# A change to a kernel

A Trainium2 kernel in Tile. Each change is traced through the code before it is run; then its result is given, and at the end why.

## The inputs

From the reference program:

~~~python
kernel_name = 'mk_gnn_preln_d1_gnn_r16_673c24'
~~~

The reference program's inputs, by name, type and shape:

~~~text
x: float32 [1024, 512]
src: int32 [16384]
dst: int32 [16384]
L0_gnn_cond: float32 [16, 256, 512]
L0_gnn_bn_w: float32 [512]
L0_gnn_bn_b: float32 [512]
L0_gnn_gcn_in_w: float32 [512, 512]
L0_gnn_gcn_in_b: float32 [512]
L0_gnn_gcn_out_w: float32 [512, 512]
L0_gnn_gcn_out_b: float32 [512]
L0_gnn_Wq: float32 [4, 512, 512]
L0_gnn_Wk: float32 [4, 512, 512]
L0_gnn_Wv: float32 [4, 512, 512]
L0_gnn_Wo: float32 [4, 512, 512]
L0_gnn_ln2_w: float32 [4, 512]
L0_gnn_ln2_b: float32 [4, 512]
L0_gnn_ln3_w: float32 [4, 512]
L0_gnn_ln3_b: float32 [4, 512]
L0_gnn_geglu_w: float32 [4, 512, 4096]
L0_gnn_geglu_b: float32 [4, 4096]
L0_gnn_ffo_w: float32 [4, 2048, 512]
L0_gnn_ffo_b: float32 [4, 512]
~~~

## The kernel

This version passes the check below. Parts that the changes do not touch are left out, as marked.

~~~python
from contextlib import ExitStack, contextmanager, nullcontext
import concourse.bass as bass
import concourse.tile as tile
from concourse import mybir
from concourse.masks import make_identity
from concourse._compat import with_exitstack
F32 = mybir.dt.float32
F16 = mybir.dt.float16
BF16 = mybir.dt.bfloat16
F32R = mybir.dt.float32r
I32 = mybir.dt.int32
AF = mybir.ActivationFunctionType
OP = mybir.AluOpType
AX = mybir.AxisListType
P = 128
EPS = 1e-5
RSQRT_SEED = float(0x5F3759DF)
TINY = 2.0 ** -12
INWARD = 1.0 - 2.0 ** -13
# ... lines 20 to 46 left out
):
    nc = tc.nc
    pin = tc.keep_in_program_order
    N, D = x.shape
    E = src.shape[0]
    BS, M, DC = cond.shape
    L = Wq.shape[0]
    DFF = ffo_w.shape[1]
    H = 8
    DH = D // H
    NB = N // P
    KC = D // P
    HP = H // 2
    ET = E // P
    NPG = N // BS
    NG = NB
    R = DFF // D
    MB = M // P
    assert (D, DC, DH, NPG) == (512, 512, 64, 64) and M == 256
    const = ctx.enter_context(tc.tile_pool(name="const", bufs=1))
    slots = ctx.enter_context(tc.tile_pool(name="slots", bufs=36))
    work = ctx.enter_context(tc.tile_pool(name="work", bufs=10))
    hpool = ctx.enter_context(tc.tile_pool(name="hpool", bufs=1))
    rows = ctx.enter_context(tc.tile_pool(name="rows", bufs=1))
    small = ctx.enter_context(tc.tile_pool(name="small", bufs=4))
    dram = ctx.enter_context(tc.tile_pool(name="dram", bufs=1, space=bass.MemoryType.DRAM))
    psum = ctx.enter_context(tc.tile_pool(name="psum", bufs=8, space=bass.MemoryType.PSUM))
    @contextmanager
    def waiting_for(ins, engine):
        traced = nc.cur_bb.bb.instructions
        n = len(traced)
        yield
        for i in traced[n:]:
            if i.engine == engine:
                tc.add_manual_dep(i, ins.ins.name, mybir.DependencyInfo(
                    mybir.DependencyClass.Sync, mybir.DependencyReason.DATA))
    @contextmanager
    def in_order(engine):
        traced = nc.cur_bb.bb.instructions
        n = len(traced)
        before = next((i for i in reversed(traced) if i.engine == engine), None)
        yield
        for i in traced[n:]:
            if i.engine == engine:
                if before is not None:
                    tc.add_manual_dep(i, before.name, mybir.DependencyInfo(
                        mybir.DependencyClass.NoSync, mybir.DependencyReason.DATA))
                before = i
    def bank(name):
        return psum.tile([P, 512], F32, tag="bank", name=name)
    def t512(name, dtype=F32):
        return work.tile([P, 512], dtype, tag="t512", name=name)
    def slot(name):
        return slots.tile([P, 2, 512], F32, tag="slot", name=name)
    def slots_of(n, name):
        return [slot(f"{name}_{i}") for i in range(n)]
    def load_w(w2d, name):
        w = slots_of(2, name)
        for i in range(2):
            load_w.last = nc.sync.dma_start(
                w[i], w2d[2 * i * P:2 * (i + 1) * P, :].rearrange("(k p) f -> p k f", p=P)
            )
        return w
    def load_row(vec, offset, name, t=None):
        t = rows.tile([P, D], F32, tag="row", name=name) if t is None else t
# ... lines 112 to 142 left out
    def moments(xts, name, kept=None):
# ... lines 144 to 149 left out
    def scaled(xts, mv, rstd, name, to=None):
# ... lines 151 to 159 left out
    def transposed(t, name, each=lambda ins: ins):
        pt = bank(f"tr_{name}")
        for k in range(4):
            transposed.last = each(nc.tensor.transpose(pt[:, k * P:(k + 1) * P],
# ... lines 164 to 169 left out
    cols = const.tile([P, 4 * L * KC + 2 * KC], F32, name="cols")
    gcols = const.tile([P, L * 2 * DFF // P], F32, name="gcols")
    dinv = const.tile([P, NB], F32, name="dinv")
    x_mean = const.tile([P, 2, NB], F32, name="x_mean")
    x_root, x_shift = (const.tile([P, NB], F32, name=n) for n in ("x_root", "x_shift"))
    c_dram = dram.tile([NB, P, NB, P], F32, name="c_dram")
    dinv_dram = dram.tile([NB, P], F32, name="dinv_dram")
    left_dram = dram.tile([NB, P, N], F32, name="left_dram")
    LN2W, LN2B, LN3W, LN3B = (i * L * KC for i in range(4))
    BNW = 4 * L * KC
    BNB = BNW + KC
    hall = hpool.tile([P, NB, D], F32, name="hall")
# ... lines 182 to 187 stand in the diff
        t.tensor_tensor(t2, b22, t1, OP.subtract)
        return (t_last or t).tensor_tensor(t4, b21, t2, OP.subtract)
    def sums_of_a(t, a11, a12, a21, a22, s1, s2, s4):
        t.tensor_tensor(s1, a21, a22, OP.add)
        t.tensor_tensor(a21, a11, a21, OP.subtract)
        t.tensor_tensor(s2, s1, a11, OP.subtract)
        return t.tensor_tensor(s4, a12, s2, OP.subtract)
    def halves_of(t):
        return t.rearrange("p (a b) -> p a b", a=2)
    def turn_cond(g, by=(0, 1), each=lambda ins: ins):
        t = slots_of(2, f"ct_0_{g}")
        for i, ctile in enumerate(raw_conds.pop(g)):
            pt = four(transposed(ctile, f"cond_{g}_{i}", each))
            for k in range(2):
# ... lines 202 to 204 left out
                else:
                    nc.scalar.copy(to, of)
# ... lines 207 to 219 left out
    def load_cond(l, g):
        if g < NG:
            raw_x[l, g] = slots_of(2, f"ct_{l}_{g}")
            for k in range(2):
                nc.sync.dma_start(raw_x[l, g][k].rearrange("p a b -> p (a b)"),
                                  cond_dram[g][:, 1024 * k:1024 * (k + 1)])
    left = None
    def blocks_of_w(w):
        return [w[k][:, :, d * M:(d + 1) * M] for d in range(2) for k in range(2)]
    def multiply(to, left, right, cols_of, start, each=lambda ins: ins):
        for n, (l0, l1, r0, r1) in enumerate(cols_of):
            at = to if len(cols_of) == 1 else to[:, n * (r1 - r0):(n + 1) * (r1 - r0)]
            for k in range(2):
                each(nc.tensor.matmul(at, left[:, k, l0:l1], right[:, k, r0:r1],
                                      start=start and n == 0 and k == 0,
                                      stop=n == len(cols_of) - 1 and k == 1,
# ... lines 236 to 246 stand in the diff
        return parts
    def right_parts(x, name, room=None):
        parts = [slots_of(len(x), f"{n}_{name}") for n in ("bh", "bl", "bs")]
        for i, (h, l, s, x) in enumerate(zip(*parts, x)):
            nc.scalar.mul(twelve_bits(h), x, INWARD / TINY)
            for k in range(2):
                hk, lk, sk = (t[:, k, :] for t in (h, l, s))
                nc.vector.scalar_tensor_tensor(twelve_bits(l)[:, k, :], x[:, k, :], 1.0 / TINY, hk,
                                               OP.mult, OP.subtract)
                if room:
                    more = room(f"{name}_{i}_{k}")
                    nc.scalar.mul(more, hk, TINY)
                    nc.gpsimd.tensor_tensor(twelve_bits(s)[:, k, :], lk, more, OP.subtract)
                else:
                    right_parts.last = nc.vector.scalar_tensor_tensor(
                        twelve_bits(s)[:, k, :], hk, -TINY, lk, OP.mult, OP.add)
        return parts
    def split_cond(l, g):
        if g < NG:
            if l == 0:
                save_cond(g)
            conds[g] = left_parts(raw_x.pop((l, g)), f"c_{l}_{g}")
    conds = {}
    def plain(to, left, c, right, of=range(KC)):
# ... lines 271 to 273 left out
    class Twelve:
        def __init__(self, name, left, c, right, to, by):
            self.name, self.left, self.c, self.right = name, left, c, right
            self.to, self.by = to, by
        def multiply(self, which, start, stop):
            left, right = self.left[which], self.right[which]
            for k in range(KC):
                pin(nc.tensor.matmul(self.bank,
# ... lines 282 to 285 left out
                                     skip_group_check=True))
# ... lines 287 to 313 left out
    def keys(l, g, wk, n=0, by=(0, 1)):
        to = blocks_in(kTs, g, f"kT_{l}_{g}")
        return [Twelve(f"k_{l}_{g}_{c}", wk, c, conds[g], to(c), by[c % 2]) for c in range(n, KC)]
    def values(l, g, wv, n=0, by=(0, 1)):
        to = blocks_in(vs, g, f"v_{l}_{g}")
# ... lines 319 to 322 left out
    gp = graph.enter_context(tc.tile_pool(name="graph", bufs=1))
# ... lines 324 to 328 left out
    for nb in range(NB):
        (nc.scalar if nb % 2 else nc.sync).dma_start(xb[nb], x[nb * P:(nb + 1) * P, :])
    fetch_cond(0)
    raw_wk = load_w(Wk[0], "wk_0")
    fetch_cond(1)
    w_in = load_w(gcn_in_w, "w_in")
    raw_wv = load_w(Wv[0], "wv_0")
# ... lines 336 to 343 left out
    at = 0
# ... lines 345 to 364 left out
    high = gp.tile([ET, P], F32, name="high")
# ... lines 366 to 397 left out
    (_, load_act, load_pe, load_dve, _), (unsorted,) = nc.values_load_multi_w_load_instructions(total_out, min_val=0,
                                                                   max_val=2 * P)
# ... lines 400 to 407 left out
    for nb, xn in enumerate(scaled(xb, mean, root, "x", xb)):
# ... lines 409 to 437 left out
    def project_steps(nb, hT, w, name, emit):
        ph = bank(f"hw_{name}_{nb}")
        c0 = (nb % 4) * P
        for k in range(KC):
            nc.tensor.matmul(ph, hT[nb // 4][k // 2][:, k % 2, c0:c0 + P],
                             w[k // 2][:, k % 2, :], start=(k == 0), stop=(k == KC - 1),
                             skip_group_check=True)
# ... lines 445 to 447 left out
        for _ in project_steps(*args):
            pass
    def rows_of(name):
        pairs = slots_of(NB // 2, name)
        return [pairs[nb // 2][:, nb % 2, :] for nb in range(NB)]
# ... lines 453 to 458 left out
    sums = slot("sums")
# ... lines 460 to 462 left out
    def degrees(d, of, part):
# ... lines 464 to 467 left out
        degrees.last = nc.tensor.matmul(pdeg[:, d:d + 1], of_d, ones, start=True, stop=True,
                                        skip_group_check=True)
    def low_hot(t, name):
        hot = gp.tile([P, P], BF16, tag="low", name=name, bufs=5)
# ... lines 472 to 483 left out
    def count(t):
        if t % 8 == 0:
            lows.update(zip(range(t + 4, t + 8), low_hots(t + 4, 4)))
        low = lows.pop(t) if t in lows else low_hot(t, f"lo_{t}")
# ... lines 488 to 512 left out
    def count_any():
        pe = bank("edges_any")
        for i, of in enumerate((edges_f[:, 2, :], high)):
# ... lines 516 to 521 left out
        for quarter in range(4):
            of = [bank(f"ca_{quarter}_{s}") for s in range(4)]
            n0 = quarter * 2 * P
            for t in range(ET):
                low = low_hot(t, f"la_{quarter}_{t}")
# ... lines 527 to 556 left out
        nc.sync.dma_start(hall, bass.AP(tensor=gcn_in_b.tensor, offset=gcn_in_b.offset,
                                        ap=[[0, P], [0, NB], [1, D]]))
# ... lines 559 to 588 left out
        for _ in steps:
# ... lines 590 to 602 left out
    with waiting_for(rsqrt.first, mybir.EngineType.PE):
        begin("k1", 0, raw_wk, raw_x[0, 1])
    def of_twelve_bits(rows):
        return [t.bitcast(F32R) for t in rows]
# ... lines 607 to 617 left out
    def aggregate_turned(pa, counts, parts, sources, half, stop):
        for k in range(KC):
            for s in sources:
                for i, part in enumerate(parts):
                    nc.tensor.matmul(pa[k], part[s][:, k * P:(k + 1) * P],
# ... lines 623 to 625 left out
                                     skip_group_check=True)
# ... lines 627 to 638 left out
    parts_pool = graph.enter_context(tc.tile_pool(name="parts", bufs=NB))
    high_rows = [parts_pool.tile([P, 512], F32, tag="high", name=f"high_{nb}") for nb in range(NB)]
    parts_in = of_twelve_bits(high_rows), of_twelve_bits(rows_of("hs_low"))
    for nb in range(NB):
# ... lines 643 to 656 left out
    def turn(xn, to_halves, c0, wcol, bcol, name, by=(0, 1), each=lambda ins: ins):
# ... lines 658 to 666 left out
    def weight_sums(w, name):
        s = slots_of(2, name)
        blk = blocks_of_w(w)
        s1, s2, s4 = (halves_of(s[i // 2][:, i % 2, :]) for i in range(3))
        weight_sums.last = sums_of_a(nc.gpsimd, *blk, s1, s2, s4)
        return [blk[0], blk[1], s4, blk[3], s1, s2, blk[2]]
    def scores(l, g, qT, kT):
        c0 = (g % 4) * P
        probs = {}
        banks = [bank(f"sc_{l}_{g}_{u}") for u in range(4)]
# ... lines 677 to 702 left out
    def mix(l, g, probs, v, hooks, each=pin):
# ... lines 704 to 735 left out
        mix.last = nc.vector.tensor_copy(oT, po)
# ... lines 737 to 743 left out
    def wo_sums(wo):
        b11, b12, b21, b22 = (wo[k][:, :, d * M:(d + 1) * M] for k in range(2) for d in range(2))
        sums = four_wide("wo_sums")
        t1, t2, t3, t4 = (halves_of(sums[:, i, :]) for i in range(4))
        for to, of, less in ((t1, b12, b11), (t3, b22, b12), (t2, b22, t1), (t4, b21, t2)):
            nc.gpsimd.tensor_tensor(to, of, less, OP.subtract)
        return [b11, b21, b22, t4, t1, t2, t3]
    def pair_sums(l, g, oTs):
        n = f"{l}_{g}"
        t = nc.gpsimd
        a11, a12, a21, a22 = (halves_of(oT[:, k * M:(k + 1) * M]) for oT in oTs for k in range(2))
        s, more = acc_tile(f"os_{n}"), acc_tile(f"om_{n}")
        s1, s2, s4 = (halves_of(x) for x in (s[:, :M], s[:, M:], more[:, :M]))
# ... lines 757 to 759 left out
        pair_sums.last = t.tensor_tensor(s4, a12, s2, OP.subtract)
        return [a11, a12, s4, a22, s1, s2, a21], more[:, M:], acc_tile(f"ou_{n}")
    def attn_out_pair(g, left, p1, kept, right, ab, cd, each=lambda ins: ins):
        t = nc.gpsimd
        a, b, c, d = ab[:, :M], ab[:, M:], cd[:, :M], cd[:, M:]
        h11, h12, h21, h22 = (h[g + i][:, j * M:(j + 1) * M] for i in range(2) for j in range(2))
        def product(i, to, start):
            multiply(to, left[i], right[i], [(0, P, 0, M)], start, each)
# ... lines 768 to 770 left out
        product(6, c, True)
        nc.scalar.copy(p7, c)
        yield
        product(5, b, False)
        nc.vector.tensor_tensor(u2, b, p1, OP.add)
        t.tensor_tensor(p7, p7, u2, OP.add)
        product(4, d, False)
        nc.vector.tensor_tensor(h22, d, h22, OP.add)
        t.tensor_tensor(h22, p7, h22, OP.add)
        yield
        product(1, a, False)
        nc.vector.tensor_tensor(h11, a, h11, OP.add)
        product(3, c, False)
        nc.vector.tensor_tensor(h21, c, h21, OP.add)
        t.tensor_tensor(h21, u2, h21, OP.add)
        yield
        product(2, d, False)
        nc.vector.tensor_tensor(h12, d, h12, OP.add)
        t.tensor_tensor(h12, u2, h12, OP.add)
    def order7(blk, s1, s2, s4):
        return [blk[0], blk[1], s4, blk[3], s1, s2, blk[2]]
# ... lines 792 to 799 stand in the diff
        return order7([*wval, *wgate], *s)
    def out_weights(t, l, r, wff):
        s = slots_of(2, f"wffs_{l}_{r}")
        b11, b12, b21, b22 = (wff[k][:, :, d * M:(d + 1) * M] for k in range(2) for d in range(2))
        t1, t2, t4 = (halves_of(s[i // 2][:, i % 2, :]) for i in range(3))
        sums_of_b(t, b11, b12, b21, b22, t1, t2, t4)
        return [b11, b21, b22, t4, t1, t2, b12]
    class Quad:
        def __init__(self, l, r, c, left, right, f):
            self.n, self.c, self.f = f"{l}_{r}_{c}", c, f
            self.cv = l * 2 * DFF // P + r * KC + c
            self.left, self.right = left, right
        def product(self, i, to, start, each=lambda ins: ins):
            multiply(to, self.left[i], self.right[i],
                     [(self.c * P, (self.c + 1) * P, 0, 512)], start, each)
        def first(self):
            self.a = bank(f"ga_{self.n}")
            self.product(0, self.a, True)
            self.s1 = acc_tile(f"gs1_{self.n}")
            nc.scalar.copy(self.s1, self.a)
# ... lines 820 to 824 left out
        def rest(self, fill):
            n, bias = self.n, gcols[:, self.cv:self.cv + 1]
            b, c, d = (bank(f"{x}_{n}") for x in ("gb", "gc", "gd"))
            u2, u3 = (acc_tile(f"g{x}_{n}") for x in ("u2", "u3"))
            g0, g1 = (t512(f"{x}_{n}") for x in ("g0", "g1"))
            f0, f1 = self.f.of(self.c)
            def add(to, x, y):
                self.last = pin(nc.vector.tensor_tensor(to, x, y, OP.add))
            self.product(5, b, True, pin)
            add(u2, b, self.s1)
            fill()
            self.product(6, c, True, pin)
            add(u3, c, u2)
            fill()
            self.product(4, d, True, pin)
            add(g1, d, u3)
            self.gate(g1, n)
            fill()
            self.product(3, c, False, pin)
            add(g0, c, u2)
            self.gate(g0, n)
            fill()
            self.product(2, d, False, pin)
# ... lines 848 to 853 stand in the diff
        nc.scalar.mul(h.bitcast(F32R), x, INWARD / TINY)
        for k in range(2):
            more = t512(f"{name}_{k}")
            nc.scalar.mul(more, h[:, k, :], 1.0 + TINY)
            yield
            pin(nc.vector.scalar_tensor_tensor(s.bitcast(F32R)[:, k, :], x[:, k, :], 1.0 / TINY,
                                               more, OP.mult, OP.subtract))
    def finish_right(name, x, h):
        low = slot(name)
        for k in range(2):
            yield low
            pin(nc.vector.scalar_tensor_tensor(low.bitcast(F32R)[:, k, :], x[:, k, :], 1.0 / TINY,
                                               h[:, k, :], OP.mult, OP.subtract))
    def split_left(x, h, l, s):
        pin(nc.scalar.mul(h.bitcast(F32R), x, INWARD * TINY))
        pin(nc.vector.scalar_tensor_tensor(l.bitcast(F32R), h, -1.0 / TINY, x, OP.mult, OP.add))
        for at in range(0, x.shape[-1], 512):
            h_at, l_at, s_at = (t[:, at:at + 512] for t in (h, l, s.bitcast(F32R)))
            pin(nc.gpsimd.tensor_tensor(s_at, h_at, l_at, OP.subtract))
# ... lines 873 to 876 left out
    class Chunk:
        def __init__(self, l, r, c):
            self.n, self.c = f"{l}_{r}_{c}", c
            self.cv = l * 2 * DFF // P + r * KC + c
            self.x = [flat(slot(f"gxa_{self.n}")), t512(f"gxb_{self.n}")]
            if c % 2 == 0:
                tag = ("row", "last")[c // 2]
                Chunk.room = rows.tile([P, D], F32, tag=tag, name=f"gy_{self.n}")
            self.last = columns_of(Chunk.room)[:, c % 2]
            for k, n in enumerate((2, 1)):
                for j in range(2):
                    c0 = j * DFF + r * D + c * P
                    of = geglu_w[l][2 * k * P:2 * (k + 1) * P, c0:c0 + P]
                    nc.sync.dma_start(columns_of(self.x[k])[:, n * j],
                                      of.rearrange("(k p) f -> p k f", p=P))
            self.parts = [None, None]
        def sums(self):
            a, b = (columns_of(x) for x in self.x)
            for to, x, y, op in ((a[:, 3], a[:, 2], b[:, 1], OP.add),
                                 (a[:, 2], a[:, 0], a[:, 2], OP.subtract),
                                 (a[:, 1], a[:, 3], a[:, 0], OP.subtract),
                                 (self.last, b[:, 0], a[:, 1], OP.subtract)):
                pin(nc.gpsimd.tensor_tensor(to, x, y, op))
        def split(self, low):
            if low:
                to = [t512(f"g{n}b_{self.n}") for n in "hls"]
            else:
                to = [flat(slot(f"g{n}a_{self.n}")) for n in "hls"]
            split_left(self.x[low], *to)
            self.parts[low] = [columns_of(t.bitcast(F32R)) for t in to]
        def part(self, i, which):
            n = SPLIT.index(i)
            return self.parts[n // 4][which][:, n % 4]
        def multiply(self, i, which, to, start, stop):
            for k in range(2):
                pin(nc.tensor.matmul(to, self.part(i, which)[:, k, :],
                                     self.rights[i][which].bitcast(F32R)[:, k, :],
                                     start=start and k == 0, stop=stop and k == 1,
                                     skip_group_check=True))
# ... lines 916 to 933 left out
        def steps(self, sum_next):
            n, bias = self.n, gcols[:, self.cv:self.cv + 1]
            def add(to, x, y):
                pin(nc.vector.tensor_tensor(to, x, y, OP.add))
# ... lines 938 to 941 left out
            s1, u2, u3 = (acc_tile(f"g{x}_{n}") for x in ("s1", "u2", "u3"))
# ... lines 943 to 946 left out
            yield
# ... lines 948 to 950 left out
            self.scale_onto(1, s1)
# ... lines 952 to 955 left out
            self.scale_onto(3, u3)
            yield
            a = self.end(1)
            yield
            g0 = acc_tile(f"g0_{n}")
            self.gate(g0, self.end(3))
            for k in range(2):
                pin(nc.tensor.matmul(d, self.last[:, k, :], self.rights[2][:, k, :], start=False,
                                     stop=k == 1, skip_group_check=True))
            f0, f1 = self.f.of(self.c)
            pin(nc.vector.scalar_tensor_tensor(f0, a, bias, g0, OP.add, OP.mult))
# ... lines 967 to 1040 stand in the diff
        def __init__(self, l, c, left, right, qT):
            self.n, self.c, self.left, self.right = f"{l}_{c}", c, left, right
            self.to = blocks_of_q(qT, c)
        def product(self, i, to, start):
            multiply(to, self.left[i], self.right[i],
                     [(self.c * P, (self.c + 1) * P, 0, 512)], start)
        def first(self):
            self.a = bank(f"qa_{self.n}")
            self.product(0, self.a, True)
            self.s1 = acc_tile(f"qs1_{self.n}")
            nc.scalar.copy(self.s1, self.a)
        def second(self):
            self.product(1, self.a, False)
            nc.scalar.copy(self.to[0][0], self.a)
        def rest(self):
            def add(to, of, term):
                nc.vector.tensor_tensor(to, of, term, OP.add)
            b, c, d = (bank(f"{x}_{self.n}") for x in ("qb", "qc", "qd"))
            u2, u3 = (acc_tile(f"{x}_{self.n}") for x in ("qu2", "qu3"))
            self.product(5, b, True)
            add(u2, b, self.s1)
            self.product(6, c, True)
            add(u3, c, u2)
            self.product(4, d, True)
            add(self.to[1][1], d, u3)
            self.product(3, c, False)
            add(self.to[1][0], c, u2)
            self.product(2, d, False)
            add(self.to[0][1], d, u2)
    def queries(l, wq):
        qT = [slots_of(2, f"qT_{l}_{i}") for i in range(2)]
        right = [lnT[0][0], lnT[0][1], lnT[1][1], lnS[2], lnS[0], lnS[1], lnT[1][0]]
        quads = [QueryQuad(l, c, wq, right, qT) for c in range(2)]
# ... lines 1074 to 1085 left out
        of = [lnT[i][k][:, :, c0:c0 + P] for k in range(2) for i in range(2)]
# ... lines 1087 to 1095 left out
    def scale_first(half, root):
        blocks = range(4 * half, 4 * half + 4)
        xns.update(zip(blocks, scaled([h[nb] for nb in blocks], mv_first[half], root,
                                      f"ln2_0_{4 * half}")))
        scale_first.last = scaled.last
# ... lines 1101 to 1103 left out
        scaled_by_act.last = nc.vector.scalar_tensor_tensor(less, mv.rearrange("p (n c) -> p n c", c=2)[:, :, 0], -1.0,
                                       root, OP.mult, OP.mult)
# ... lines 1106 to 1113 left out
    def take_moments(l, blocks, start=0, stop=None):
        n, name = len(blocks), f"{l}_{blocks[0]}"
        stop = stop or n
        if not start:
            mv_ready[blocks[0]] = small.tile([P, 2 * n], F32, tag=f"mv{n}", name=f"mv_{name}", bufs=2)
        moments_into(mv_ready[blocks[0]][:, 2 * start:2 * stop], [h[nb] for nb in blocks[start:stop]],
                     f"ln2_{name}_{start}")
    def ready_first(l, blocks):
        mv, name = mv_ready.pop(blocks[0]), f"ln2_{l}_{blocks[0]}"
        to_scale.append(scaled_by_act(blocks, mv, deviations(mv, name), name))
    def turn_first(l, blocks, by=((0, 1),)):
        for i, nb in enumerate(blocks):
            xn, c0 = xns.pop(nb), nb % 4 * P
            turn(xn, lnT[nb // 4], c0, LN2W + l * KC, LN2B + l * KC, f"ln2_{l}_{nb}",
                 by[i % len(by)], pin)
    nc.vector.tensor_scalar(cols[:, :2 * L * KC], cols[:, :2 * L * KC], DH ** -0.5, None, OP.mult)
    lnT = [slots_of(2, f"ln2T_0_{i}") for i in range(2)]
    wk = right_parts(raw_wk, "wk_0")
    split_cond(0, 0)
    wv = right_parts(raw_wv, "wv_0")
    aggregate(parts_in, "in", into_h_and_norm)
    graph.close()
    accs = ctx.enter_context(tc.tile_pool(name="accs", bufs=6))
# ... lines 1137 to 1147 stand in the diff
        nc.sync.dma_start(dinv_dram.rearrange("n p -> p n"), dinv)
        row = [t512(f"dinv_{half}") for half in range(2)]
        for half in range(2):
# ... lines 1151 to 1162 stand in the diff
            units = keys(l, 0, wk, by=(0, 0)) + values(l, 0, wv, by=(0, 0))
            units[0].to()
            with waiting_for(right_parts.last, mybir.EngineType.Pool):
                wq = weight_sums(wq, f"wqs_{l}")
        else:
            scale_first(1, deviations(mv_first[1], "ln2_0_4"))
            with waiting_for(scale_first.last, mybir.EngineType.Pool):
                wq = weight_sums(wq, "wqs_0")
            kTs[0], vs[0], kTs[1] = (begun[n] for n in ("k0", "v0", "k1"))
            units = keys(0, 0, wk, 2) + values(0, 0, wv, 1)
        def turn_some():
            nonlocal lnT
            if l:
                lnT = [slots_of(2, f"ln2T_{l}_{i}") for i in range(2)]
                with in_order(mybir.EngineType.DVE):
                    take_moments(l, half[1], 0, 2)
                    turn_first(l, half[0], ((1, 1), (0, 0)))
                    take_moments(l, half[1], 2)
                    ready_first(l, half[1])
                    lnS.extend(ln_sums(l))
# ... lines 1183 to 1216 left out
        ln3T, ln3S, right = [], [], []
# ... lines 1218 to 1228 left out
        def ln3_turn(nb, by=(0, 1), each=lambda ins: ins):
# ... lines 1230 to 1257 left out
        def nothing():
            pass
        oTs, ends = [], []
        for g in range(NG - 1):
            if g == NG - 2:
                take_ln3()
                raw = load_geglu(l, 0)
# ... lines 1265 to 1267 left out
            if g == NG - 2:
                with waiting_for(scores.last, mybir.EngineType.Pool):
                    left = geglu_weights(l, 0, *raw)
            if not g:
                with waiting_for(scores.last, mybir.EngineType.Pool):
# ... lines 1273 to 1289 left out
            if g % 2:
                blocks = pair_sums(l, g - 1, oTs)
# ... lines 1292 to 1300 left out
            if g % 2:
                pair = attn_out_pair(g - 1, *blocks, wo7, bank(f"oab_{l}_{g}"), bank(f"ocd_{l}_{g}"),
# ... lines 1303 to 1329 left out
        f, quads = quads_of(l, 0, left, right)
# ... lines 1331 to 1334 left out
        quads[0].first()
        quads[1].first()
        oT = mix(l, g, probs, vs.pop(g), (nothing, quads[2].first, nothing), lambda ins: ins)
# ... lines 1338 to 1340 left out
        quads[3].first()
        quads[0].second()
        ln3_turn(g - 1, (0, 0))
        ln3_sums(nc.vector, g - 1)
        quads[1].second()
        ln3_turn(g, (1, 1))
        summed = ln3_sums(nc.vector, g)
        with tc.issue_after(summed.ins):
            for nb in range(NB):
                add_bias(nb)
        quads[2].second()
# ... lines 1352 to 1359 stand in the diff
        begun = {i: (right[i], *more[2 * n:2 * n + 2]) for n, i in enumerate(SPLIT)}
        Chunk.rights = {2: right[2]}
        def finish_rights(*of):
            for i in of:
                x, high, mid = begun[i]
                flow = finish_right(f"gl_{l}_{i}", x, high)
                Chunk.rights[i] = high, next(flow), mid
                yield
# ... lines 1368 to 1389 stand in the diff
            if chunks:
                ready.append(Chunk(l, *chunks.pop(0)))
        def sum_chunk(n):
            if n < len(ready):
                ready[n].sums()
# ... lines 1395 to 1488 stand in the diff
        for _ in aggregate_turned(pas[half], again, parts_out, (0, 1, 4, 5), half, False):
            pass
    aT = [slots_of(2, f"aT_{half}") for half in range(2)]
    with tc.If(unsorted > 0):
        add_left_turned(slot("left_out"), hs_out, pas)
    (a11, a12), (a21, a22) = aT
    s1, s2, s3, s4 = slots_of(4, "as")
    def scale(half, k):
        nc.vector.tensor_tensor(aT[half][k // 2][:, k % 2, :], pas[half][k], dinv_row[half], OP.mult)
    def sum_up(to, x, y, op, i):
        nc.vector.tensor_tensor(to[:, i, :], x[:, i, :], y[:, i, :], op)
    for k in aggregate_turned(pas[0], again, parts_out, (6, 7, 2, 3), 0, True):
        scale(0, k)
    for k in aggregate_turned(pas[1], again, parts_out, (6, 7, 2, 3), 1, True):
        scale(1, k)
        sum_up(*((s3, a11, a21, OP.subtract) if k < 2 else (s1, a21, a22, OP.add)), k % 2)
    for sums in (s2, s1, a11), (s4, a12, s2):
        for i in range(2):
            sum_up(*sums, OP.subtract, i)
    class Rows:
        def __init__(self, p):
            self.p, self.at = p, slice(p * P, (p + 1) * P)
            self.x = bank(f"px_{p}")
            self.base = base[p], base[p + 4]
            self.w = acc_tile(f"pw_{p}")
        def product(self, i, to, start):
            left = (a11, a12, s4, a22, s1, s2, s3)[i]
            multiply(to, left[:, :, self.at], w_out[i], [(0, P, 0, M)], start)
        def add(self, row, at, of, engine=nc.vector):
            at = self.base[row][:, at]
            engine.tensor_tensor(at, of, at, OP.add)
        def store(self, row):
            nb = self.p + 4 * row
            nc.sync.dma_start(out[nb * P:(nb + 1) * P, :], self.base[row])
# ... lines 1523 to 1554 left out
        for step in Rows.shared, Rows.third, Rows.fourth, Rows.lower, Rows.upper:
# ... lines 1556 to 1588 left out
~~~

## The check

Each version is built for the chip and then run in the instruction-level simulator with its race detector on. The run must end, and the outputs must be finite and agree with the reference within bounds. A version can fail by a data race, a semaphore race, a deadlock, NaN or inf, wrong values, a read of memory that it has not written, or a refusal by the build. The simulator fills memory that was never written with NaN and refuses most reads of bytes that still belong to an earlier tile. Tile gives a tile its slot at its first write; tiles of one tag take their slots in the order in which the code first writes them, while other ready work may be reordered; a deadlock over slots is found when the kernel is built.

## Change 1, to the kernel above

~~~diff
--- before.py
+++ after.py
@@ -182,6 +182,7 @@
     h = [hall[:, nb, :] for nb in range(NB)]
     base_dram = dram.tile([NB, P, D], F32, name="base_dram")
     cond_dram = dram.tile([NG, P, 4 * 512], F32, name="cond_dram")
+    f_dram = dram.tile([DFF // P, P, 2, 512], F32, name="f_dram")
     def sums_of_b(t, b11, b12, b21, b22, t1, t2, t4, t_last=None):
         t.tensor_tensor(t1, b12, b11, OP.subtract)
         t.tensor_tensor(b12, b22, b12, OP.subtract)
@@ -236,11 +237,14 @@
                                       skip_group_check=True))
     def twelve_bits(t):
         return t.bitcast(F32R)
-    def left_parts(x, name):
-        parts = [slots_of(2, f"{n}_{name}") for n in ("ah", "al", "as")]
+    def left_parts(x, name, t=None):
+        parts = [slots_of(len(x), f"{n}_{name}") for n in ("ah", "al", "as")]
         for h, l, s, x in zip(*parts, x):
             nc.scalar.mul(twelve_bits(h), x, INWARD * TINY)
             nc.vector.scalar_tensor_tensor(twelve_bits(l), h, -1.0 / TINY, x, OP.mult, OP.add)
+            if t:
+                t.tensor_tensor(twelve_bits(s), h, l, OP.subtract)
+                continue
             for k in range(2):
                 nc.gpsimd.tensor_tensor(twelve_bits(s)[:, k, :], h[:, k, :], l[:, k, :],
                                         OP.subtract)
@@ -792,8 +796,6 @@
     def load_geglu(l, r):
         return [load_w(geglu_w[l][:, r * D:(r + 1) * D], f"wval_{l}_{r}"),
                 load_w(geglu_w[l][:, DFF + r * D:DFF + (r + 1) * D], f"wgate_{l}_{r}")]
-    def load_out(l, r):
-        return load_w(ffo_w[l][r * D:(r + 1) * D, :], f"wff_{l}_{r}")
     def geglu_weights(l, r, wval, wgate):
         s = slots_of(3, f"ges_{l}_{r}")
         sums_of_a(nc.gpsimd, *wval, *wgate, *s)
@@ -848,6 +850,7 @@
             add(d, d, u2)
             pin(nc.vector.scalar_tensor_tensor(f0, self.a, bias, g0, OP.add, OP.mult))
             pin(nc.vector.scalar_tensor_tensor(f1, d, bias, g1, OP.add, OP.mult))
+            self.f.store(self.c)
             fill()
     SPLIT = (0, 5, 6, 4, 1, 3)
     def begin_right(name, x, h, s):
@@ -967,74 +970,73 @@
             add(d, d, u2)
             yield
             pin(nc.vector.scalar_tensor_tensor(f1, d, bias, g1, OP.add, OP.mult))
+            self.f.store(self.c)
     class Gated:
         def __init__(self, l, r):
-            self.n, self.tiles, self.s = f"{l}_{r}", [], None
+            self.n, self.r, self.tiles = f"{l}_{r}", r, []
         def of(self, c):
             if c == len(self.tiles):
                 self.tiles.append(slot(f"fT_{self.n}_{c}"))
             return [self.tiles[c][:, i, :] for i in range(2)]
-        def sums(self, c, t=nc.vector, each=lambda ins: ins):
-            if c < 2:
-                a11, a21 = self.of(c)
-                each(t.tensor_tensor(a21, a11, a21, OP.subtract))
-                return
-            if c == 2:
-                self.s = slots_of(3, f"fs_{self.n}")
-            (a11, a21), (a12, a22) = self.of(c - 2), self.of(c)
-            s1, s2, s4 = (x[:, c % 2, :] for x in self.s)
-            each(t.tensor_tensor(s2, a22, a21, OP.subtract))
-            each(t.tensor_tensor(s1, s2, a11, OP.add))
-            Gated.last = each(t.tensor_tensor(s4, a12, s2, OP.subtract))
-        def left(self):
-            blocks = [[self.of(2 * j + k)[i] for k in range(2)] for i in range(2) for j in range(2)]
-            return order7(blocks, *([x[:, k, :] for k in range(2)] for x in self.s))
+        def store(self, c):
+            nc.sync.dma_start(f_dram[self.r * KC + c], self.tiles[c])
     def quads_of(l, r, left, right):
         f = Gated(l, r)
         return f, [Quad(l, r, c, left, right, f) for c in range(KC)]
-    def ffn_out(l, r, s, left, right, kept, each=lambda ins: ins, beside=()):
-        n = f"{l}_{r}_{s}"
-        u = kept[s]
-        a, b, c, d = (bank(f"{x}_{n}") for x in ("fa", "fb", "fc", "fd"))
-        h11, h12, h21, h22 = (hall[:, 4 * i + 2 * s:4 * i + 2 * s + 2, j * M:(j + 1) * M]
-                              for i in range(2) for j in range(2))
-        def product(i, to, start):
-            for q in range(2):
+    UNITS = DFF // (2 * P)
+    class Output:
+        def __init__(self, l):
+            self.l, self.raw, self.f, self.raw_w, self.w, self.banks = l, {}, {}, {}, {}, {}
+        def fetch(self, n):
+            if n < 2 * UNITS:
+                s, u = divmod(n, UNITS)
+                self.raw[n] = slot(f"fr_{self.l}_{n}")
+                nc.sync.dma_start(
+                    self.raw[n].rearrange("p c (i n) -> p c i n", i=2),
+                    f_dram[2 * u:2 * u + 2, :, :, s * M:(s + 1) * M].rearrange("c p i n -> p c i n"))
+        def split(self, n):
+            if n in self.raw:
+                self.f[n] = left_parts([self.raw.pop(n)], f"f_{self.l}_{n}", nc.vector)
+        def fetch_w(self, u):
+            if u < UNITS:
+                self.raw_w[u] = slot(f"wff_{self.l}_{u}")
+                nc.sync.dma_start(self.raw_w[u], ffo_w[self.l][2 * u * P:2 * (u + 1) * P, :].rearrange(
+                    "(k p) f -> p k f", p=P))
+        def split_w(self, u):
+            if u in self.raw_w:
+                x, name = self.raw_w.pop(u), f"wff_{self.l}_{u}"
+                h, l, s = self.w[u] = [slot(f"{n}_{name}") for n in ("bh", "bl", "bs")]
+                nc.scalar.mul(twelve_bits(h), x, INWARD / TINY)
                 for k in range(2):
-                    each(nc.tensor.matmul(to[:, q * M:(q + 1) * M],
-                                          left[i][k][:, (2 * s + q) * P:(2 * s + q + 1) * P],
-                                          right[i][:, k, :], start=start and q == 0 and k == 0,
-                                          stop=q == 1 and k == 1, skip_group_check=True))
-        def add(to, of):
-            each(nc.vector.tensor_tensor(to, halves_of(of), to, OP.add))
-        product(0, a, True)
-        if r:
-            each(nc.vector.tensor_tensor(u, a, u, OP.add))
-            for do in beside[2:3]:
-                do()
-        else:
-            nc.scalar.copy(u, a)
-        product(6, c, True)
-        add(h22, c)
-        product(4, d, True)
-        add(h22, d)
-        for do in beside[3:]:
-            do()
-        product(5, b, True)
-        each(nc.vector.tensor_tensor(u, b, u, OP.add))
-        if r == R - 1:
-            for to in (h22, h21, h12):
-                add(to, u)
-        for do in beside[:1]:
-            do()
-        product(1, a, False)
-        add(h11, a)
-        for do in beside[1:2]:
-            do()
-        product(3, c, False)
-        add(h21, c)
-        product(2, d, False)
-        add(h12, d)
+                    yield
+                    pin(nc.vector.scalar_tensor_tensor(
+                        twelve_bits(l)[:, k, :], x[:, k, :], 1.0 / TINY, h[:, k, :], OP.mult,
+                        OP.subtract))
+                    yield
+                    pin(nc.vector.scalar_tensor_tensor(
+                        twelve_bits(s)[:, k, :], h[:, k, :], -TINY, l[:, k, :], OP.mult, OP.add))
+        def ahead(self):
+            for u in range(UNITS):
+                yield from self.split_w(u)
+                self.fetch_w(u + 2)
+        def unit(self, n):
+            s, u = divmod(n, UNITS)
+            left, right = self.f.pop(n), self.w[u]
+            for b in range(4):
+                if u == 0:
+                    self.banks[b] = [bank(f"{x}_{self.l}_{s}_{b}") for x in ("fy", "fx")]
+                y, x = self.banks[b]
+                for which, to in enumerate((y, y, x)):
+                    for k in range(2):
+                        pin(nc.tensor.matmul(
+                            to, twelve_bits(left[which][0])[:, k, b * P:(b + 1) * P],
+                            twelve_bits(right[which])[:, k, :],
+                            start=u == 0 and which != 1 and k == 0,
+                            stop=u == UNITS - 1 and which != 0 and k == 1, skip_group_check=True))
+                if u == UNITS - 1:
+                    to = h[4 * (b // 2) + 2 * s + b % 2]
+                    nc.vector.scalar_tensor_tensor(to, y, 1.0 + TINY, to, OP.mult, OP.add)
+                    nc.vector.tensor_tensor(to, x, to, OP.add)
     def blocks_of_q(qT, c):
         return [[qT[n][d][:, c, :] for n in range(2)] for d in range(2)]
     class QueryQuad:
@@ -1137,11 +1139,7 @@
     wos = ctx.enter_context(tc.tile_pool(name="wos", bufs=1))
     def four_wide(name):
         return wos.tile([P, 4, 512], F32, tag="wos", name=name)
-    def load_last():
-        w = load_w(gcn_out_w, "w_out")
-        pairs = slots_of(NB // 2, "base")
-        for i, pair in enumerate(pairs):
-            nc.sync.dma_start(pair, base_dram[2 * i:2 * i + 2].rearrange("n p d -> p n d"))
+    def load_counts():
         again = [t.bitcast(F32R).rearrange("p a b -> p (a b)") for t in slots_of(NB, "ce")]
         for to, of in zip(again, c_dram):
             nc.gpsimd.dma_start(to, of.rearrange("p d n -> p (d n)"))
@@ -1151,12 +1149,34 @@
             of = dinv_dram[4 * half:4 * half + 4].rearrange("n p -> (n p)")
             nc.sync.dma_start(row[half], bass.AP(tensor=of.tensor, offset=of.offset,
                                                  ap=[[0, P], [1, 512]]))
-        return w, [pairs[nb // 2][:, nb % 2, :] for nb in range(NB)], again, row
+        return again, row
+    def load_base():
+        pairs = slots_of(NB // 2, "base")
+        for i, pair in enumerate(pairs):
+            nc.sync.dma_start(pair, base_dram[2 * i:2 * i + 2].rearrange("n p d -> p n d"))
+        return [pairs[nb // 2][:, nb % 2, :] for nb in range(NB)]
+    hs_out = []
+    def into_parts(nb):
+        for rows in hs_out:
+            if nb not in rows:
+                rows.take(nb)
+        high, low = (rows[nb].bitcast(F32R) for rows in hs_out)
+        nc.scalar.mul(high, h[nb], dinv[:, nb:nb + 1])
+        nc.vector.scalar_tensor_tensor(low, h[nb], dinv[:, nb:nb + 1], hs_out[0][nb], OP.mult,
+                                       OP.subtract)
+    class RowsInTurn(dict):
+        def __init__(self, name):
+            self.name = name
+        def take(self, nb):
+            pair = slot(f"{self.name}_{nb // 2}")
+            for i in range(2):
+                self[nb // 2 * 2 + i] = pair[:, i, :]
     wq = load_w(Wq[0], "wq_0")
     ffb = load_row(ffo_b, 0, "ffb_0")
     with tc.issue_after(load_w.last.ins):
         for d in range(NB):
             nc.sync.dma_start(c_dram[:, :, d, :].rearrange("s p n -> p s n"), by_sources(C[d]))
+    again = dinv_row = w_out = raw_wv = None
     for l in range(L):
         lnS = []
         if l:
@@ -1352,8 +1372,6 @@
         quads[3].second()
         last = l == L - 1
         lnT = None
-        kept = [t512(f"kept_{l}_{i}") for i in range(2)]
-        raw_out = load_out(l, 0)
         more = [slot(f"gr_{l}_{i}") for i in range(2 * len(SPLIT) - 2)]
         wide = four_wide(f"gr_{l}")
         more.extend(wide[:, 2 * i:2 * i + 2, :] for i in range(2))
@@ -1368,22 +1386,13 @@
                 for _ in flow:
                     yield
         def all_parts():
-            for i in (0, 1, 5, 6, 4, 3):
+            for i in SPLIT:
                 yield from begin_right(f"gt_{l}_{i}", *begun[i])
-                if i < 2:
-                    yield from finish_rights(i)
+                yield from finish_rights(i)
         parts = all_parts()
         next(parts)
         def fill():
             next(parts, None)
-        for c, q in enumerate(quads):
-            q.rest(fill)
-            if c == 0:
-                with waiting_for(q.last, mybir.EngineType.Pool):
-                    wff = out_weights(nc.gpsimd, l, 0, raw_out)
-            f.sums(c, nc.gpsimd if c < 3 else nc.vector, pin)
-        for _ in parts:
-            pass
         chunks = [(r, c) for r in range(1, R) for c in range(KC)]
         ready = []
         def load():
@@ -1395,94 +1404,104 @@
         def split(n, low):
             if n < len(ready):
                 ready[n].split(low)
-        load()
-        sum_chunk(0)
-        def finish(*of):
-            for _ in finish_rights(*of):
-                pass
-        def split_both():
-            split(0, False)
-            split(0, True)
-        finish(5)
-        ffn_out(l, 0, 0, f.left(), wff, kept, pin, (lambda: finish(6), split_both))
+        for c, q in enumerate(quads):
+            q.rest(fill)
+            if c == 1:
+                load()
+                sum_chunk(0)
+            if c == 2:
+                split(0, False)
+                split(0, True)
+        for _ in parts:
+            pass
         load()
         sum_chunk(1)
-        ffn_out(l, 0, 1, f.left(), wff, kept, pin,
-                (lambda: finish(4), lambda: (finish(3), split(1, False))))
-        load()
-        raw_out = load_out(l, 1)
-        def split_next(n):
-            split(n, False)
-            load()
+        output = Output(l)
+        ahead = output.ahead()
         before = None
         for r in range(1, R):
+            f = Gated(l, r)
             for c in range(KC):
+                if (r, c) == (2, 0):
+                    output.fetch_w(0)
+                    output.fetch_w(1)
+                if (r, c) == (R - 1, KC - 1):
+                    output.fetch(0)
+                    output.fetch(1)
                 chunk = ready.pop(0)
                 flow = chunk.steps(lambda: sum_chunk(1))
-                chunk.f = f if c else Gated(l, r)
+                chunk.f = f
                 next(flow)
-                if c > 2 or r == 1 and c or r > 1 and c == 0:
-                    split_next(0)
+                split(0, False)
+                load()
                 for step in range(3):
                     if before:
                         next(before, None)
-                        if step == 2 and c == 0:
-                            f.sums(KC - 1, nc.vector, pin)
                     next(flow)
-                output = r > 1 and c < 2
-                if not output:
-                    split(0, True)
-                if c:
-                    f.sums(c - 1, nc.vector, pin)
+                    if r > 1 and len(output.w) < 5:
+                        next(ahead)
+                split(0, True)
                 before = flow
-                if c == 0:
-                    kept_f, f = f, chunk.f
-                if output:
-                    ffn_out(l, r - 1, c, kept_f.left(), wff, kept, pin,
-                            (lambda: split(0, True), lambda: split_next(1)))
-                    if c == 1:
-                        raw_out = load_out(l, r)
-                if c == (KC - 1 if r + 1 < R else KC - 2):
-                    wff = out_weights(nc.gpsimd, l, r, raw_out)
+        output.split(0)
         for _ in range(3):
             next(before, None)
-        f.sums(KC - 1, nc.vector, pin)
-        fT = f.left()
+        def nothing():
+            pass
+        beside = {}
         if last:
-            w_out, base, again, dinv_row = load_last()
-            with waiting_for(Gated.last, mybir.EngineType.Pool):
-                w_out = out_weights(nc.gpsimd, L, 0, w_out)
-            ffn_out(l, R - 1, 0, fT, wff, kept)
+            hs_out.extend(RowsInTurn(f"hs_{n}_out") for n in ("high", "low"))
+            def begin_last():
+                for nb in (0, 1, 4, 5):
+                    into_parts(nb)
+            def fetch_counts():
+                nonlocal again, dinv_row
+                again, dinv_row = load_counts()
+            def fetch_last():
+                nonlocal w_out
+                w_out = out_weights(nc.gpsimd, L, 0, load_w(gcn_out_w, "w_out"))
+            beside = {8: begin_last, 9: fetch_counts, 13: fetch_last}
         else:
-            raw_wk = load_w(Wk[l + 1], f"wk_{l + 1}")
-            load_cond(l + 1, 0)
-            raw_wv = load_w(Wv[l + 1], f"wv_{l + 1}")
-            wk = [[], [], []]
-            def split_wk(i):
-                for part, t in zip(wk, right_parts(raw_wk[i:i + 1], f"wk_{l + 1}_{i}")):
+            half = [0, 1, 4, 5], [2, 3, 6, 7]
+            wk, wv = [[], [], []], [[], [], []]
+            def fetch_next():
+                nonlocal raw_wk
+                raw_wk = load_w(Wk[l + 1], f"wk_{l + 1}")
+                load_cond(l + 1, 0)
+            def fetch_values():
+                nonlocal raw_wv
+                raw_wv = load_w(Wv[l + 1], f"wv_{l + 1}")
+            def split_of(to, raw, name, i):
+                for part, t in zip(to, right_parts(raw[i:i + 1], f"{name}_{l + 1}_{i}")):
                     part.extend(t)
-            half = [0, 1, 4, 5], [2, 3, 6, 7]
-            with in_order(mybir.EngineType.DVE):
-                ffn_out(l, R - 1, 0, fT, wff, kept, pin, (lambda: split_wk(0), lambda: split_wk(1)))
-                ffn_out(l, R - 1, 1, fT, wff, kept, pin, (lambda: ready_first(l + 1, half[0]),
-                                                          lambda: None,
-                                                          lambda: split_cond(l + 1, 0),
-                                                          lambda: take_moments(l + 1, half[0])))
+            def norm_first():
+                take_moments(l + 1, half[0], 2)
+                ready_first(l + 1, half[0])
+            def fetch_more():
+                nonlocal wq, ffb
                 wq = load_w(Wq[l + 1], f"wq_{l + 1}")
                 ffb = load_row(ffo_b, (l + 1) * D, f"ffb_{l + 1}")
                 load_cond(l + 1, 1)
-                wv = right_parts(raw_wv, f"wv_{l + 1}")
-    hs_out = [rows_of("hs_high_out"), rows_of("hs_low_out")]
-    parts_out = [of_twelve_bits(rows) for rows in hs_out]
-    def into_parts(nb):
-        nc.scalar.mul(parts_out[0][nb], h[nb], dinv[:, nb:nb + 1])
-        nc.vector.scalar_tensor_tensor(parts_out[1][nb], h[nb], dinv[:, nb:nb + 1],
-                                       hs_out[0][nb], OP.mult, OP.subtract)
-    for nb in (0, 1, 4, 5):
-        into_parts(nb)
-    ffn_out(L - 1, R - 1, 1, fT, wff, kept)
+            beside = {8: lambda: (fetch_next(), take_moments(l + 1, half[0], 0, 2)),
+                      9: lambda: split_of(wk, raw_wk, "wk", 0),
+                      10: lambda: split_of(wk, raw_wk, "wk", 1),
+                      11: lambda: (norm_first(), fetch_values()),
+                      12: lambda: split_cond(l + 1, 0),
+                      13: lambda: split_of(wv, raw_wv, "wv", 0),
+                      14: fetch_more}
+        with in_order(mybir.EngineType.DVE):
+            for n in range(2 * UNITS):
+                output.fetch(n + 2)
+                output.split(n + 1)
+                for _ in range(4):
+                    next(ahead, None)
+                output.unit(n)
+                beside.get(n, nothing)()
+            if not last:
+                split_of(wv, raw_wv, "wv", 1)
     for nb in (6, 7, 2, 3):
         into_parts(nb)
+    parts_out = [{nb: of.bitcast(F32R) for nb, of in rows.items()} for rows in hs_out]
+    base = load_base()
     pas = []
     for half in range(2):
         pas.append([bank(f"agg_out_{half}_{k}") for k in range(KC)])
~~~

### Trace

1. Diff in order.
 - `f_dram`: DRAM `[DFF // P, P, 2, 512]`, a new buffer.
 - `left_parts`: sized by `len(x)`, with an optional engine `t` for the third part. Tag "slot".
 - `load_out` is removed.
 - `Quad.rest` and `Chunk.steps` end with `self.f.store(self.c)`, a sync DMA into `f_dram`.
 - `Gated` loses its sums and gains `store`.
 - `ffn_out` is replaced by `Output`: `fr_`, three `ah/al/as`, `wff_`, and three `bh/bl/bs` tiles, all tag "slot"; banks `fy`, `fx`, eight per half.
 - `load_last` is split into `load_counts` and `load_base`; `into_parts` and `RowsInTurn` move up.
 - `kept` and `raw_out` go; `all_parts` finishes all six rights; the chunk loop drives `ahead`; the tail becomes `2 * UNITS` units with `beside`.

2. Value of R. `DFF = R * 512`, `UNITS = 2 * R`. The loop runs `2 * UNITS` units, and `beside` has keys 8 to 14; key 14 loads `wq` for the next layer. That needs at least 15 units, so R is at least 4. R = 4 gives UNITS = 8 and 16 units; a larger R only adds chunks. `f_dram` index `self.r * KC + c` reaches 15, inside 16 rows.

3. Layout through `f_dram`. Is the node order kept? `fetch` takes columns `s*M:(s+1)*M` of both `i`, viewed as `p c i n`. Column block b of 128 has i = b // 2 and offset b % 2, i.e. node block `4*(b//2) + 2*s + b%2`, which is the `h[...]` written. The `c` index is k, as are the two row blocks of `ffo_w` from `2*u*P`. Orders agree.

4. Is each f row stored before its fetch? `fetch(0)` and `fetch(1)` read rows 0 to 3, stored by the quads. Rows 14 and 15 are fetched at n = 5, after `next(before, None)` has ended the last chunk. The Trainium skill says that two DMAs on a queue are not ordered without a completion wait; `f_dram` is a Tile tile, so its store and fetch are tracked. Source comes first in the trace.

5. Scaling of the split. Left h = x·TINY, l = x − h/TINY; right h = w/TINY, l = w/TINY − h, s = l − TINY·h. With `s = h - l` on the left, `y` gets h·h + l·l and `x` gets s·s. Since (hL − lL)(lR − TINY·hR) = hL·lR − TINY·hL·hR − lL·lR + TINY·lL·hR, where hL·lR and TINY·lL·hR are the cross terms in w units once their scales are joined, adding `(1+TINY)*y` leaves hL·hR, TINY·lL·hR, hL·lR and a TINY·lL·lR remainder. Since x = hL/TINY + lL and w = TINY(hR + lR), the products hL·hR, hL·lR and TINY·lL·hR are exactly the wanted ones. The remainder TINY·lL·lR is the wanted last term too. Closed.

6. PSUM in `unit`. At u = 0 each of four b takes `fy` and `fx`: 8 banks of 8, as `bufs=8`. At u = 7 they are read out. For s = 1 each waits for its earlier bank's read. `start` is set on which 0 (bank y) and which 2 (bank x), so the first write of each bank clears it, and it is one group per bank. `beside` entries for n < 15 visible here use no bank. Closed.

7. Slots while the quads run. `bufs=36`. Live: right 7 (`lnT`-like four and three sums), left `wval` 2, `wgate` 2, `ges` 3, and `more` 10 (two of twelve come from `four_wide`). That is 24. Lows: six over the phase. At c = 3: at most 24 + 6 + gxa's three parts 3 = 33, plus f tiles, each freed by its store. It fits within 36, with little to spare; the hidden lines could hold little else.

8. Slots in the chunk loop, fixed part. `Chunk.rights[i] = high, next(flow), mid` for the six of SPLIT: 18 tiles, of which 2 lie in `wide`, so 16 slots. `Chunk.rights = {2: right[2]}` adds 1. All chunks multiply with `self.rights[i][which]`, and the last product uses `self.rights[2]`. So 17 slots stay live until chunk (3, 3).
 A check of the counting on the code before: at (r = 2, c = 1) `ffn_out` runs with 17 + kept f 4 + `fs` 3 + new f 1 + `raw_out` and `wffs` 4 + parts of two chunks 6 + one gxa 1 = 36. The pool holds exactly that.

9. Slots added by `ahead`. `fetch_w(0)` and `fetch_w(1)` at (2, 0): 2 slots. `split_w(u)` makes three slots, `self.w[u] = [slot(...) for n in ("bh", "bl", "bs")]`, and yields 4 times (two for each k). `next(ahead)` runs 3 times a chunk while `len(output.w) < 5`.
 - Nexts 1 to 4: w[0]. Next 5 ends it, runs `fetch_w(2)`, then starts w[1].
 - Next 9 starts w[2]. Nexts 1 to 12 are used by r = 2.
 - Next 13, at (3, 0) step 0: w[3] starts, after `fetch_w(4)`.
 - Next 17, at (3, 1) step 1: `len` is 4, so it goes on: `fetch_w(5)`, then w[4] starts.
 None of w[0..4] can be released in this phase: `output.unit(n)` reads `self.w[u]`, and it first runs after the chunk loop; each is even read again for s = 1.

10. Does next 17 fit? Live tiles with accesses still to come:
 - rights 17;
 - w[0] to w[3]: 12, sum 29;
 - raw 4 (read by the split now starting) and raw 5 (just fetched): 31;
 - three first parts of chunk (3, 2): `split(0, False)` ran before the steps of (3, 1), and its products are later: 34;
 - gxa of chunk (3, 3), fetched by `load()` in (3, 1), split only in (3, 2): 35.
 w[4] asks for 3 more: 38 against 36. This leaves out parts of chunk (3, 1) itself and its f tile, so hidden lines of `steps` cannot lower it.

11. Could a slot come free from something later? `bh` takes the 36th. `bl` is first written by the pinned `scalar_tensor_tensor` that also reads raw 4, so raw 4 cannot be released before `bl` has a slot. Raw 5 is read by `split_w(5)`, later. w[0..3] need units. The rights need the products of (3, 2) and (3, 3); (3, 3) needs its own `gh/gl/gs` slots, of the same tag and first written later in code order, so behind `bl`. gxa of (3, 3) is released only by that same split. The parts of (3, 2) are released by its steps, whose `fT_` output also needs a slot behind `bl`, and whose products come after in the pinned PE order. Its matmuls might run ahead where PE is not held, but gated output and bank release depend on `fT_`, and `bs` and the six or more later slots would still be short. At the end of (3, 2)'s split of (3, 3), the need is 17 + 15 + raws 2 + parts 3 = 37 with no other chunk tile at all, so the pool is short even with every chunk (3, 2) tile released.

12. Step 11's last sum is the firmest. Raw 4 is still unsplit past `bh` when `len` reaches 5, because the generator stops at its first yield, and raw 5 waits in `raw_w`. So 15 + 2 + 17 = 34 slots are pinned through chunks (3, 2) and (3, 3), leaving 2, while `split(0, False)` for (3, 3) writes three tiles, all read by its products with the rights. No order of ready work changes this.

13. Remaining places, briefly. `left_parts(..., nc.vector)` with fp32 SBUF operands is legal. `again`, `dinv_row`, `w_out` and `raw_wv` are bound before their `nonlocal`. `RowsInTurn.take` makes pairs before use; `parts_out` is built after all eight rows. The 4-dimensional source of `fetch` is not settled by the Trainium skill, so nothing rests on it.

14. Weighing. Indices, layout and arithmetic hold. The slot tag is over-subscribed on every schedule: 34 slots held across chunk (3, 3), which needs 3. The build is expected to find a cycle of slot waits before any simulation starts.

Verdict before the run: it deadlocks (chance of passing: 6 in 100).

### Result

The version deadlocked.

~~~text
DeadlockException: Deadlock detected!
Tile ffb_1_20090 (needed by I-20091, InstDMACopy from kernel.py::112) is waiting for a slot of tag 'row' of pool 'rows' (bufs=1); all of that tag's slots are held by gy_0_3_0_18931.
Tile bh_wff_0_4_19255 (needed by I-19258, InstActivation from kernel.py::1009) is waiting for a slot of tag 'slot' of pool 'slots' (bufs=36); all of that tag's slots are held by bh_wff_0_0_18756, bh_wff_0_1_18867, bh_wff_0_2_18999, bh_wff_0_3_19144, bl_wff_0_0_18757, bl_wff_0_1_18868, bl_wff_0_2_19000, bl_wff_0_3_19145, bs_wff_0_0_18758, bs_wff_0_1_18869, bs_wff_0_2_19001, bs_wff_0_3_19146, gha_0_3_2_19212, gl_0_0_18182, gl_0_1_18334, gl_0_3_18354, gl_0_4_18287, gl_0_5_18217, gl_0_6_18244, gla_0_3_2_19213, gr_0_0_18150, gr_0_1_18151, gr_0_2_18152, gr_0_3_18153, gr_0_4_18154, gr_0_5_18155, gr_0 [cut]
If the tiles on a line above must be live at the same time, raise bufs= for their tag or give some of them another tag.
  line 1604, in kernel: with _tile.TileContext(nc) as tc:
~~~

## Trying a fix

Steps 9, 10 and 12 found it: the message's `bh_wff_0_4` asks tag 'slot' (bufs=36) while four complete `wff_0_0` to `wff_0_3` triples stand beside the rights; the list is cut. The bound `len(output.w) < 5` needs lowering; `fetch_counts` at 9 also oversubscribes.

~~~diff
--- before.py
+++ after.py
@@ -1439,5 +1439,5 @@
                         next(before, None)
                     next(flow)
-                    if r > 1 and len(output.w) < 5:
+                    if r > 1 and len(output.w) < 2:
                         next(ahead)
                 split(0, True)
@@ -1460,5 +1460,5 @@
                 nonlocal w_out
                 w_out = out_weights(nc.gpsimd, L, 0, load_w(gcn_out_w, "w_out"))
-            beside = {8: begin_last, 9: fetch_counts, 13: fetch_last}
+            beside = {8: begin_last, 10: fetch_counts, 13: fetch_last}
         else:
             half = [0, 1, 4, 5], [2, 3, 6, 7]
~~~

Bound 2 leaves w[0], `bh` of w[1] and two raws: 6 slots. With 17 rights, two chunks' parts, two `fr_`, three `f` parts and two `fT_`, that is at most about 36. Five calls of `ahead` before the tail still complete w[n] before unit n. The tail peaks near 33, and near 35 with the counts at 10. Hidden lines may hold a further slot, and faults in the never simulated tail may surface. Chance of passing: 72 in 100.

The patched version was refused by the build.

~~~text
ValueError: Unable to balance aps with more than 3 dims for APs fr_0_0_19346 and f_dram_97 with shapes [128, 4, 1, 256] and [128, 2, 2, 256]; aps [[1024, 128], [256, 4], [1, 1], [1, 256]] and [[1024, 128], [131072, 2], [512, 2], [1, 256]]
  Generated at kernel.py:994
  line 1604, in kernel: with _tile.TileContext(nc) as tc:
~~~

### A second try, on top of the first

The slot deadlock no longer shows; the build now refuses a DMA that it hid. The message names `fr_0_0` and `f_dram`: `Output.fetch` moves `p c i n`. On the tile side c and i join into a step of 256 and a count of 4. On the DRAM side c steps 131072 and i steps 512 while a row holds only M = 256 elements, so nothing joins, and the access pattern keeps four dims where three are the most that can be balanced. The change's `fetch` lines set it off. A repair has to move the same bytes in patterns of three dims. One DMA for each `i` does so: partition, c and 256 contiguous elements on both sides, in the same place in the tile. `store` and `fetch_w` already need three or fewer.

~~~diff
--- before.py
+++ after.py
@@ -992,7 +992,8 @@
                 s, u = divmod(n, UNITS)
                 self.raw[n] = slot(f"fr_{self.l}_{n}")
-                nc.sync.dma_start(
-                    self.raw[n].rearrange("p c (i n) -> p c i n", i=2),
-                    f_dram[2 * u:2 * u + 2, :, :, s * M:(s + 1) * M].rearrange("c p i n -> p c i n"))
+                for i in range(2):
+                    nc.sync.dma_start(
+                        self.raw[n][:, :, i * M:(i + 1) * M],
+                        f_dram[2 * u:2 * u + 2, :, i, s * M:(s + 1) * M].rearrange("c p n -> p c n"))
         def split(self, n):
             if n in self.raw:
~~~

Both sides become [128, 2, 256] with a contiguous last dim, and the two DMAs fill columns 0 to 511 of both c, so `split` reads only written bytes. Tile tracks both against the stores and the split, and no slot is added. What remains is the simulation of the new tail, which has not run: hidden uses of `hs_out`, rounding of the longer sums and races. The arithmetic and indices held in steps 3 and 5. Chance of passing: 77 in 100.

The patched version passed the check.

The run confirms both repairs together (the patched version was not run on a chip). They cure both faults; the lower bound gives up part of the weight splitting done ahead in the chunk loop. "`fetch_counts` at 9 also oversubscribes" is unproven: unit 10's products can free slots, and no run tested that move alone. "Steps 9, 10 and 12 found it" overstates step 12, whose 34 recounts to 32.

## Why change 1 failed

By the stated check, a tile needs its slot at its first write, in code order within a tag; operands whose reader stands after the loop therefore add to the loop's standing tiles. Here four complete sets of split output weights and two raw ones stood beside the 17 rights and the chunks' own tiles when `bh_wff_0_4` asked for a slot. Before the change, the weights were prepared for one `r` at a time: the loop read those of `r - 1` before it prepared those of `r`, and only the last `r`'s were read after it, so they did not pile up. The second fault's rule comes from the build's refusal: a DMA must balance in at most three dims after joining, and one per `i` does.

On a chip. The build stops while the instructions are being ordered, so no program exists and nothing reaches a chip.

The trace in hindsight. Steps 9 and 10 decided it: the seventeenth `next(ahead)`, at (3, 1) step 1, opens `w[4]` with 35 slots held by the trace's own sum. Step 10 is false in "`w[4]` asks for 3 more: 38": the generator stops at its first yield and `len(output.w)` is then 5, so only `bh` of that set is first written in the chunk loop and the request is 1; `bl` and `bs` are first written after the loop. Step 11 is false in "`bh` takes the 36th": the message shows `bh_wff_0_4` itself waiting, with all 36 held. It is also false in placing the slots of chunk (3, 3) and the `fT_` tile behind `bl`, which comes later than both in code order, and its sum of 37 recounts to 35.

Step 12's 15 is 13 for the same reason, so 32 slots are pinned, not 34, and the 3 for chunk (3, 3) would fit in the 4 left; that sum, repeated in step 14, proves no shortage on every schedule. Taking `right[2]` as one slot rests on left-out lines, and so did step 7's room in the quad phase.

Step 1 is false in that `RowsInTurn` moves up: the class is new. Step 2 is false in "a larger R only adds chunks": `UNITS` is `2 * R` there, so the tail gains units as well. Neither decided the verdict. The result settles R as at least 4, since `gy_0_3_0` exists. The `row` wait was not foreseen. The 4-dimensional source that step 13 left open was a second fault: the first try's run refused that DMA. The passing run bears out the layout of step 3 and the arithmetic of step 5 for the patched version.

To carry over. When a change prepares operands ahead inside a loop, count by hand how many generator steps run there and how many tiles of the tag stay live until a reader placed after the loop, then add the loop's own standing tiles against `bufs`. For a new DMA, count also the dims that are left on each side once neighbours that can join have joined.
